# A change to a kernel

A Trainium2 kernel in Tile. Each change is traced through the code before it is run; then its result is given, and at the end why.

## The inputs

From the reference program:

~~~python
kernel_name = 'mk_adj_ffn_d2_adj_256_067d38'
~~~

The reference program's inputs, by name, type and shape:

~~~text
x: float32 [64, 256, 256]
adj: int32 [256, 256]
L0_gnn_W: float32 [256, 256]
L0_gnn_a: float32 [128]
L0_ffn_weight: float32 [256, 256]
L0_ffn_bias: float32 [256]
L1_gnn_W: float32 [256, 256]
L1_gnn_a: float32 [512, 1]
L1_ffn_router_w: float32 [8, 256]
L1_ffn_w1: float32 [8, 256, 256]
L1_ffn_b1: float32 [8, 256]
L1_ffn_w2: float32 [8, 256, 256]
L1_ffn_b2: float32 [8, 256]
~~~

## The kernel

This version passes the check below.

~~~python
import heapq
from contextlib import ExitStack
import concourse.bass as bass
import concourse.tile as tile
from concourse import mybir
from concourse._compat import with_exitstack
from concourse.masks import make_identity
F32 = mybir.dt.float32
I32 = mybir.dt.int32
AF = mybir.ActivationFunctionType
ALU = mybir.AluOpType
AX = mybir.AxisListType
P = 128
SLOT_ENGINES = [mybir.EngineType.SP, mybir.EngineType.PE, mybir.EngineType.DVE]
SYNC = mybir.DependencyQuery.ANY_SYNC
AFTER = mybir.DependencyInfo(mybir.DependencyClass.Sync, mybir.DependencyReason.DATA)
def rows_to_all(ap: bass.AP, n: int) -> bass.AP:
    return bass.AP(tensor=ap.tensor, offset=ap.offset, ap=[[0, P], [1, n]])
@with_exitstack
def kernel_body(
    ctx: ExitStack,
    tc: tile.TileContext,
    x: bass.AP,
    adj: bass.AP,
    w0: bass.AP,
    a0: bass.AP,
    wf: bass.AP,
    bf: bass.AP,
    w1g: bass.AP,
    a1g: bass.AP,
    router: bass.AP,
    w1: bass.AP,
    b1: bass.AP,
    w2: bass.AP,
    b2: bass.AP,
    out: bass.AP,
):
    nc = tc.nc
    B, N, D = x.shape
    E = router.shape[0]
    H = 4
    HD = D // H
    KT = D // P
    NT = N // P
    EPS = 1e-5
    SLOPE0, SLOPE1 = 0.2, 0.01
    CHUNKS = (4,) * 12 + (2,) * 6 + (1, 1)
    ROUTED = sum(CHUNKS)
    DENSE = B - ROUTED
    assert DENSE > 0
    NTC = max(CHUNKS) * NT
    PAIR = 2 * P
    CAP = ROUTED * NT * P // PAIR + 1
    ROW = D + 4
    TICKS = 3
    const = ctx.enter_context(tc.tile_pool(name="const", bufs=1))
    io = ctx.enter_context(tc.tile_pool(name="io", bufs=2))
    work = ctx.enter_context(tc.tile_pool(name="work", bufs=2))
    small = ctx.enter_context(tc.tile_pool(name="small", bufs=4))
    keep = ctx.enter_context(tc.tile_pool(name="keep", bufs=1))
    psum = ctx.enter_context(tc.tile_pool(name="psum", bufs=2, space=bass.MemoryType.PSUM))
    def bank(name, shape):
        t = psum.tile([P, 2 * D], F32, tag="bank", name=name, bufs=8)
        n = 1
        for s in shape:
            n *= s
        t = t[:, :n]
        if len(shape) == 2:
            t = t.rearrange("p (a b) -> p a b", a=shape[0])
        elif len(shape) == 3:
            t = t.rearrange("p (a b c) -> p a b c", a=shape[0], b=shape[1])
        return t
    x_rows = x.rearrange("b n d -> (b n) d")
    out_rows = out.rearrange("b n d -> (b n) d")
    def load_batch(b):
        t = io.tile([P, NT, D], F32, tag="xin", name=f"xin_{b}", bufs=6)
        nc.sync.dma_start(
            out=t, in_=x_rows[b * N : (b + 1) * N, :].rearrange("(t p) d -> p t d", p=P)
        )
        return t
    def load_blocks(b):
        t = io.tile([P, N // S, KT * S], F32, tag="xblk", name=f"xblk_{b}", bufs=3)
        for g in range(P // S):
            nc.sync.dma_start(
                out=t[g * S : (g + 1) * S],
                in_=x[b].rearrange("(c q) (g f) -> g q c f", q=S, g=P // S)[g],
            )
        return t
    S = 32
    def turned(dst, blocks):
        nc.vector.transpose(
            dst.rearrange("p k (c q) -> p k c q", q=S),
            blocks.rearrange("p c (a k) -> p k c a", k=KT),
        )
        return dst
    def by_block(ap):
        return ap.rearrange("p (a k) -> p k a", k=KT)
    AHEAD, BLOCKS_AHEAD = 3, 2
    ident = const.tile([P, P], F32, tag="ident", name="ident")
    make_identity(nc, ident)
    ones = const.tile([P, P], F32, tag="ones", name="ones")
    nc.vector.memset(ones, 1.0)
    mean_w = const.tile([P, P], F32, tag="mean_w", name="mean_w")
    nc.vector.memset(mean_w, 1.0 / D)
    mhalf = const.tile([P, 2 * NT], F32, tag="mhalf", name="mhalf")
    nc.vector.memset(mhalf, -0.5)
    masks = [
        const.tile([P, NT, N], F32, tag=f"mask{layer}", name=f"mask{layer}") for layer in range(2)
    ]
    def fill_mask(layer, op):
        mf = work.tile([P, NT, N], F32, tag="xT", name=f"maskf{layer}", bufs=4)
        nc.vector.tensor_scalar(mf, adj_i, 0.0, None, op0=op)
        yield 90
        pm = bank("pm", [NT, N])
        for t in range(NT):
            for j in range(NT):
                nc.tensor.transpose(
                    pm[:, j, t * P : (t + 1) * P], mf[:, t, j * P : (j + 1) * P], ident
                )
        nc.scalar.copy(masks[layer], pm)
    def center(w, cols):
        pc = bank("pc", [cols])
        for k in range(KT):
            nc.tensor.matmul(pc, mean_w, w[:, k, :], start=(k == 0), stop=(k == KT - 1))
        yield 90
        for k in range(KT):
            nc.vector.tensor_sub(w[:, k, :], w[:, k, :], pc)
    def gnn_weights(w, a, heads, slope, name):
        rows = lambda w, k: (
            w.rearrange("(p k) o -> k p o", k=KT) if heads > 1
            else w.rearrange("(k p) o -> k p o", k=KT)
        )[k]
        d = D // heads
        wx = const.tile([P, KT, heads, d + 3], F32, tag=name, name=name)
        for k in range(KT):
            nc.sync.dma_start(
                out=wx[:, k, :, :d],
                in_=rows(w, k).rearrange("p (h d) -> p h d", h=heads),
            )
        av = work.tile([P, 2, d], F32, tag="e" if heads > 1 else "x2", name=name + "_a",
            bufs=1 if heads > 1 else 4)
        nc.scalar.dma_start(out=av.rearrange("p s d -> p (s d)"), in_=rows_to_all(a, 2 * d))
        flat = wx.rearrange("p k h c -> p k (h c)")
        return flat, lambda: score_columns(wx, av, heads, slope, name)
    def score_columns(wx, av, heads, slope, name):
        d = D // heads
        flat = wx.rearrange("p k h c -> p k (h c)")
        nc.vector.tensor_scalar(av[:, 0, :], av[:, 0, :], 1.0 - slope, None, op0=ALU.mult)
        prods = []
        for k in range(KT):
            eng = nc.vector if heads > 1 and k == 0 else nc.gpsimd
            prod = work.tile(
                [P, 2, heads, d], F32, tag=("hp", "x1", "rel", "base")[k + (0 if heads > 1 else KT)],
                name=f"{name}_p{k}", bufs=2 if heads == 1 and k else 1,
            )
            for i, part in enumerate((1, 0)):
                eng.tensor_tensor(
                    prod[:, i], wx[:, k, :, :d],
                    av[:, part : part + 1, :].to_broadcast([P, heads, d]), ALU.mult,
                )
            prods.append(prod)
        yield 90
        for k, prod in enumerate(prods):
            nc.vector.tensor_reduce(
                wx[:, k, :, d : d + 2].rearrange("p h c -> p c h"), prod, AX.X, ALU.add
            )
        for k in range(KT):
            nc.vector.tensor_scalar(
                wx[:, k, :, d + 2 : d + 3], wx[:, k, :, d : d + 1], slope - 1.0, None,
                op0=ALU.mult,
            )
        yield 90
        yield from center(flat, heads * (d + 3))
    wx0, prepare0 = gnn_weights(w0, a0, H, SLOPE0, "wx0")
    adj_i = io.tile([P, NT, N], adj.dtype, tag="xr", name="adj_i", bufs=5)
    nc.scalar.dma_start(out=adj_i, in_=adj.rearrange("(t p) j -> p t j", p=P))
    xblk = {0: load_blocks(0)}
    xin = {0: load_batch(0)}
    for _ in prepare0():
        pass
    warm = small.tile([P, 1], F32, tag="warm", name="warm", bufs=1)
    nc.scalar.activation(warm, ones[:, :1], AF.Exp)
    for _ in fill_mask(0, ALU.is_gt):
        pass
    wx1, prepare1 = gnn_weights(w1g, a1g, 1, SLOPE1, "wx1")
    wf_in = work.tile([P, KT, D], F32, tag="xT", name="wf_in", bufs=4)
    xblk.update({b: load_blocks(b) for b in range(1, BLOCKS_AHEAD)})
    xin.update({b: load_batch(b) for b in range(1, AHEAD)})
    nc.scalar.dma_start(out=wf_in, in_=wf.rearrange("(t p) i -> p t i", p=P))
    wfT = const.tile([P, KT, D], F32, tag="wfT", name="wfT")
    bias_f = const.tile([P, D], F32, tag="bias_f", name="bias_f")
    nc.scalar.dma_start(out=bias_f, in_=rows_to_all(bf, D))
    def prepare_f():
        pw = bank("pw", [KT, D])
        for t in range(KT):
            for k in range(KT):
                nc.tensor.transpose(
                    pw[:, k, t * P : (t + 1) * P], wf_in[:, t, k * P : (k + 1) * P], ident
                )
        yield 5
        nc.scalar.copy(wfT, pw)
        yield 90
        yield from center(wfT, D)
        nc.vector.tensor_scalar(bias_f, bias_f, -1.0, None, op0=ALU.add)
    r_in = work.tile([E, D], F32, tag="base", name="r_in")
    nc.scalar.dma_start(out=r_in, in_=router)
    rT = const.tile([P, KT, E], F32, tag="rT", name="rT")
    def prepare_r():
        pr = bank("pr", [KT, E])
        for k in range(KT):
            nc.tensor.transpose(pr[:, k, :], by_block(r_in)[:, k], ident[:E, :E])
        nc.vector.tensor_copy(rT, pr)
    C_B1, WROW = KT * D, KT * D + 64
    WBUFS, XBUFS, YBUFS = 7, 5, 9
    wpack = tc.dram_tile([E, P, WROW], F32, name="wpack")
    w2s = const.tile([P, E, KT * D], F32, tag="w2s", name="w2s")
    b2s = const.tile([P, E, D], F32, tag="b2s", name="b2s")
    def pack_expert(e):
        wt = io.tile([P, WROW], F32, tag="we", name=f"wt_{e}", bufs=WBUFS)
        nc.vector.memset(wt[:, C_B1:], 0.0)
        nc.sync.dma_start(
            out=wt[:, :C_B1].rearrange("p (k f) -> p k f", k=KT),
            in_=w1[e].rearrange("(p k) f -> p k f", p=P),
        )
        nc.sync.dma_start(
            out=wt[:, C_B1 : C_B1 + KT], in_=b1[e].rearrange("(t p) -> p t", p=P)
        )
        nc.sync.dma_start(
            out=w2s[:, e, :].rearrange("p (k f) -> p k f", k=KT),
            in_=w2[e].rearrange("(k p) f -> p k f", p=P),
        )
        nc.sync.dma_start(out=b2s[:, e, :], in_=rows_to_all(b2[e], D))
        yield 90
        nc.sync.dma_start(out=wpack[e], in_=wt)
    xs_d = tc.dram_tile([(E * CAP + 1) * PAIR, ROW], F32, name="xs")
    fill = const.tile([P, 2, ROW], F32, tag="fill", name="fill")
    nc.gpsimd.memset(fill, 0.0)
    nc.gpsimd.iota(
        fill[:, :, D : D + 1].bitcast(I32), pattern=[[1, 2], [1, 1]], base=(B - 1) * N,
        channel_multiplier=2,
    )
    nc.vector.memset(fill[:, :, D + 1 : D + 2], -1.0)
    based = []
    def fill_spare():
        nc.sync.dma_start(
            out=xs_d[E * CAP * PAIR :, :].rearrange("(p t) c -> p t c", t=2), in_=fill
        )
        d = nc.sync.dma_start(
            out=out_rows[(B - 1) * N :, :].rearrange("(p t) c -> p t c", t=2), in_=fill[:, :, :D]
        )
        tc.add_to_no_dep_group("out", d.ins)
        based.append(d.ins)
        yield 90
    def once(work):
        work()
        return
        yield
    setup = [
        prepare_f, prepare1, lambda: fill_mask(1, ALU.not_equal), lambda: once(prepare_r)
    ]
    setup += [lambda e=e: pack_expert(e) for e in range(E)] + [fill_spare]
    tri = const.tile([P, P], F32, tag="tri", name="tri")
    nc.gpsimd.memset(tri, 0.0)
    nc.gpsimd.affine_select(
        out=tri, in_=tri, pattern=[[1, P]], base=0, channel_multiplier=-1,
        compare_op=ALU.is_gt, fill=-1.0,
    )
    def iota(shape, pattern, base, by_partition, name):
        t = const.tile([P] + shape, F32, tag=name, name=name)
        nc.gpsimd.iota(
            t, pattern=pattern, base=base, channel_multiplier=by_partition,
            allow_small_or_imprecise_dtypes=True,
        )
        return t
    JOBS = 2 * E
    em8 = iota([E], [[1, E]], -E, 0, "em8")
    jrow = iota([JOBS], [[1, JOBS]], 0, 0, "jrow")
    region = iota([E], [[CAP, E]], 0, 0, "region")
    scan_mask = const.tile([P, E, NTC], F32, tag="scan_mask", name="scan_mask")
    nc.vector.memset(scan_mask, 1.0)
    nc.vector.memset(scan_mask[:, :, 0:1], 0.0)
    half_done = []
    def norm_stats(src):
        stats = small.tile([P, NT, 6], F32, tag="stats", name="stats")
        if half_done:
            mv, rstd = half_done[0]
            at = NT
        else:
            mv = small.tile([P, 2 * NT, 2], F32, tag="mv", name="mv", bufs=4)
            rstd = small.tile([P, 2 * NT], F32, tag="rstd", name="rstd", bufs=5)
            half_done.append((mv, rstd))
            at = 0
        for t in range(NT):
            nc.vector.bn_stats(stats[:, t, :], src[:, t, :])
            nc.vector.bn_aggr(mv[:, at + t, :], stats[:, t, :])
        if at:
            finish_norms(2 * NT)
        return mv[:, at : at + NT, :], rstd[:, at : at + NT]
    def finish_norms(n):
        mv, rstd = half_done.pop()
        nc.gpsimd.tensor_scalar_add(rstd[:, :n], mv[:, :n, 1], EPS)
        nc.gpsimd.tensor_tensor(rstd[:, :n], rstd[:, :n], mhalf[:, :n], ALU.pow)
    def transposed(src, tag="xT", bufs=4, blocks=False):
        pt = bank("pt", [KT, N])
        for t in range(NT):
            for k in range(KT):
                nc.tensor.transpose(
                    pt[:, k, t * P : (t + 1) * P],
                    by_block(src[:, t, :])[:, k] if blocks else src[:, t, k * P : (k + 1) * P],
                    ident,
                )
        dst = work.tile([P, KT, N], F32, tag=tag, name="xT", bufs=bufs)
        nc.scalar.copy(dst, pt)
        return dst
    def projected(xT, wx, heads, rstd):
        d = D // heads
        pqs = []
        for t in range(NT):
            pq = bank("pq", [heads, d + 3])
            for k in range(KT):
                nc.tensor.matmul(
                    pq.rearrange("p h c -> p (h c)"), xT[:, k, t * P : (t + 1) * P], wx[:, k, :],
                    start=(k == 0), stop=(k == KT - 1),
                )
            pqs.append(pq)
        q = work.tile([P, NT, heads, d + 3], F32, tag=f"q{heads}", name="q",
                       bufs=3 if heads > 1 else 2)
        for t, pq in enumerate(pqs):
            nc.scalar.activation(
                q[:, t, :, d:], pq[:, :, d:], AF.Exp, scale=rstd[:, t : t + 1]
            )
        return q, pqs
    def scaled(q, pqs, heads, rstd):
        d = D // heads
        for t, pq in enumerate(pqs):
            nc.vector.scalar_tensor_tensor(
                q[:, t, :, :d], pq[:, :, :d], rstd[:, t : t + 1],
                q[:, t, :, d : d + 1].to_broadcast([P, heads, d]), op0=ALU.mult, op1=ALU.mult,
            )
    q1s = []
    for i in range(2):
        t = keep.tile([P, NT, D + 1], F32, tag=f"q1_{i}", name=f"q1_{i}")
        nc.gpsimd.memset(t[:, :, D:], 1.0)
        q1s.append(t)
    def projected1(xT, rstd, b):
        q = q1s[b % 2]
        pqs = []
        for t in range(NT):
            pq = bank("pq", [D + 3])
            for k in range(KT):
                nc.tensor.matmul(
                    pq, xT[:, k, t * P : (t + 1) * P], wx1[:, k, :],
                    start=(k == 0), stop=(k == KT - 1),
                )
            pqs.append(pq)
        ex = small.tile([P, NT, 3], F32, tag="ex1", name="ex1")
        for t, pq in enumerate(pqs):
            nc.scalar.activation(ex[:, t, :], pq[:, D:], AF.Exp, scale=rstd[:, t : t + 1])
            nc.scalar.activation(
                q[:, t, :D], pq[:, :D], AF.Copy, scale=rstd[:, t : t + 1]
            )
        me = work.tile([P, NT, N], F32, tag="me", name="me", bufs=1)
        for j in range(NT):
            nc.scalar.activation(me[:, j, :], masks[1][:, j, :], AF.Copy, scale=ex[:, j, 0:1])
        return q, ex, me
    def scores1(ex, me):
        pd = bank("pd", [N])
        for t in range(NT):
            nc.tensor.transpose(
                pd[:, t * P : (t + 1) * P], ex[:, t, 1:2].to_broadcast([P, P]), ident
            )
        z = work.tile([P, NT, N], F32, tag="z", name="z", bufs=6)
        for j in range(NT):
            nc.vector.scalar_tensor_tensor(
                z[:, j, :], pd, ex[:, j, 2:3], me[:, j, :], op0=ALU.max, op1=ALU.mult
            )
        return z
    def scores(q, heads, hs, mask, probs):
        d = D // heads
        pd = bank("pd", [len(hs), N])
        for i, h in enumerate(hs):
            for t in range(NT):
                nc.tensor.transpose(
                    pd[:, i, t * P : (t + 1) * P],
                    q[:, t, h, d + 1 : d + 2].to_broadcast([P, P]), ident,
                )
        for i, h in enumerate(hs):
            z = work.tile([P, NT, N], F32, tag="z", name="z", bufs=6)
            for j in range(NT):
                nc.vector.scalar_tensor_tensor(
                    z[:, j, :], pd[:, i, :], q[:, j, h, d + 2 : d + 3], mask[:, j, :],
                    op0=ALU.max, op1=ALU.mult,
                )
            probs.append(z)
    def attended(q, heads, probs):
        d = D // heads
        pvs = []
        for t in range(NT):
            pv = bank("pv", [heads, d + 1])
            for h, z in enumerate(probs):
                for j in range(NT):
                    nc.tensor.matmul(
                        pv[:, h, :], z[:, j, t * P : (t + 1) * P], q[:, j, h, : d + 1],
                        start=(j == 0), stop=(j == NT - 1),
                    )
            pvs.append(pv)
        rinv = small.tile([P, NT, heads], F32, tag=f"rinv{heads}", name="rinv")
        for t, pv in enumerate(pvs):
            nc.vector.reciprocal(rinv[:, t, :, None], pv[:, :, d : d + 1])
        return pvs, rinv
    def batch_layers(b, c0, xng, lg):
        xb = xblk.pop(b)
        if b + BLOCKS_AHEAD < B:
            xblk[b + BLOCKS_AHEAD] = load_blocks(b + BLOCKS_AHEAD)
        xT = turned(work.tile([P, KT, N], F32, tag="xT", name="xT", bufs=4), xb)
        yield 40
        x0 = xin.pop(b)
        if b + AHEAD < B:
            xin[b + AHEAD] = load_batch(b + AHEAD)
        _, rstd = norm_stats(x0)
        yield 20
        q, pqs = projected(xT, wx0, H, rstd)
        yield -28
        scaled(q, pqs, H, rstd)
        yield 10
        probs = []
        scores(q, H, range(0, 2), masks[0], probs)
        yield 10
        scores(q, H, range(2, 4), masks[0], probs)
        yield 50
        pvs, rinv = attended(q, H, probs)
        hp = work.tile([P, NT, D], F32, tag="hp", name="hp", bufs=1)
        early = b < EARLY
        for t, pv in enumerate(pvs):
            if early:
                for h in range(H):
                    nc.scalar.activation(
                        hp[:, t, h * HD : (h + 1) * HD], pv[:, h, :HD], AF.Copy,
                        scale=rinv[:, t, h : h + 1],
                    )
                continue
            nc.vector.tensor_tensor(
                hp[:, t, :].rearrange("p (h d) -> p h d", h=H), pv[:, :, :HD],
                rinv[:, t, :, None].to_broadcast([P, H, HD]), ALU.mult,
            )
        yield 5
        ex = work.tile([P, NT, D], F32, tag="e", name="e", bufs=1)
        nc.scalar.activation(ex, hp, AF.Exp)
        x1 = work.tile([P, NT, D], F32, tag="x1", name="x1", bufs=1)
        nc.vector.scalar_tensor_tensor(x1, hp, 0.0, x0, op0=ALU.max, op1=ALU.add)
        nc.vector.scalar_tensor_tensor(x1, ex, 1.0, x1, op0=ALU.min, op1=ALU.add)
        x1b = work.tile([P, NT, D], F32, tag="x1b", name="x1b", bufs=1)
        eng = nc.gpsimd if early else nc.vector
        eng.tensor_add(x1b, x1, bias_f[:, None, :].to_broadcast([P, NT, D]))
        yield 30
        _, rstd = norm_stats(x1)
        xT = transposed(x1)
        yield 70
        pf = bank("pf", [NT, D])
        for t in range(NT):
            for k in range(KT):
                nc.tensor.matmul(
                    pf[:, t, :], xT[:, k, t * P : (t + 1) * P], wfT[:, k, :],
                    start=(k == 0), stop=(k == KT - 1),
                )
        x2 = work.tile([P, NT, D], F32, tag="x2", name="x2", bufs=4)
        for t in range(NT):
            nc.vector.scalar_tensor_tensor(
                x2[:, t, :], pf[:, t, :], rstd[:, t : t + 1], x1b[:, t, :],
                op0=ALU.mult, op1=ALU.add,
            )
        _, rstd = norm_stats(x2)
        yield 60
        xT = transposed(x2)
        yield 20
        q, ex, me = projected1(xT, rstd, b)
        yield 25
        z = scores1(ex, me)
        yield 40
        pvs, rinv = attended(q[:, :, None, :], 1, [z])
        yield 5
        rel = work.tile([P, NT, D], F32, tag="rel", name="rel", bufs=1)
        for t, pv in enumerate(pvs):
            nc.scalar.activation(
                rel[:, t, :], pv[:, 0, :D], AF.Relu, scale=rinv[:, t, :]
            )
        yield 60
        nc.vector.tensor_add(x2, x2, rel)
        mv, rstd = norm_stats(x2)
        yield 15
        by = small.tile([P, 2, NT], F32, tag="by", name="by")
        nc.vector.scalar_tensor_tensor(
            by[:, 0], mv[:, :, 0], -1.0, rstd, op0=ALU.mult, op1=ALU.mult
        )
        nc.vector.tensor_scalar(by[:, 1], rstd, 1.0, None, op0=ALU.add)
        yield 50
        xe = keep.tile([P, NT, ROW], F32, tag="xng", name="xng", bufs=XNG)
        dense = b >= ROUTED
        base = work.tile([P, NT, D], F32, tag="dbase" if dense else "base", name="base")
        for t in range(NT):
            nc.scalar.activation(
                xe[:, t, :D], x2[:, t, :], AF.Identity, bias=by[:, 0, t : t + 1],
                scale=rstd[:, t : t + 1],
            )
        for t in range(NT):
            nc.scalar.activation(
                base[:, t, :], x2[:, t, :], AF.Identity, bias=by[:, 0, t : t + 1],
                scale=by[:, 1, t : t + 1],
            )
        nc.gpsimd.iota(
            xe[:, :, D : D + 1].bitcast(I32), pattern=[[P, NT], [1, 1]], base=b * N,
            channel_multiplier=1,
        )
        xng.append(xe)
        yield 55
        if not dense:
            d = nc.sync.dma_start(
                out=out_rows[b * N : (b + 1) * N, :].rearrange("(t p) d -> p t d", p=P), in_=base
            )
            tc.declare_no_dep(
                d.ins, query=SYNC, group="out", reason="no row is added to before its chunk has been sent"
            )
            tc.add_to_no_dep_group("out", d.ins)
            based.append(d.ins)
            nc.sync.nop()
        xT = transposed(xe[:, :, :D], *(("xTd", DENSE) if dense else ()), blocks=True)
        yield 45 if early else 35
        pl = bank("pl", [NT, E])
        for t in range(NT):
            for k in range(KT):
                nc.tensor.matmul(
                    pl[:, t, :], xT[:, k, t * P : (t + 1) * P], rT[:, k, :],
                    start=(k == 0), stop=(k == KT - 1),
                )
        nc.vector.tensor_copy(lg[:, c0 : c0 + NT, :], pl)
        if dense:
            dense_batch[b] = dict(base=base, xT=xT)
    XNG = 8
    EARLY = 16
    dense_batch = {}
    def whole(out, in_):
        big = 1.5 * 2.0**23
        nc.vector.tensor_scalar(out, in_, big, None, op0=ALU.add)
        nc.vector.tensor_scalar(out, out, -big, None, op0=ALU.add)
    def chunk_tile(shape, name, c, bufs=2, dt=F32):
        return keep.tile([P] + shape, dt, tag=name, name=f"{name}_{c}", bufs=bufs)
    def top_two(c, nt, lg, first):
        rt = lambda shape, name: chunk_tile(shape, name, c)
        vec, tt = nc.vector, nc.vector.tensor_tensor
        emb = em8[:, None, :].to_broadcast([P, nt, E])
        ohs, tops, lcur = rt([2, nt, E], "ohs"), [], lg
        for k in range(2):
            top = rt([nt], f"top{k}")
            vec.tensor_reduce(top, lcur, AX.X, ALU.max)
            eq = rt([nt, E], "eq")
            tt(eq, lcur, top[:, :, None].to_broadcast([P, nt, E]), ALU.is_equal)
            tt(eq, eq, emb, ALU.mult)
            least = rt([nt], "least") if k else first
            vec.tensor_reduce(least, eq, AX.X, ALU.min)
            oh = ohs[:, k]
            tt(oh, emb, least[:, :, None].to_broadcast([P, nt, E]), ALU.is_equal)
            if k == 0:
                lcur = rt([nt, E], "l2")
                vec.scalar_tensor_tensor(lcur, oh, -3.0e38, lg, op0=ALU.mult, op1=ALU.add)
            tops.append(top)
        ed = rt([nt], "ed")
        tt(ed, tops[1], tops[0], ALU.subtract)
        return ohs, ed
    def two_weights(less, second, ed):
        nc.vector.tensor_scalar(less, ed, 1.0, None, op0=ALU.add)
        nc.vector.reciprocal(less, less)
        nc.vector.tensor_tensor(second, ed, less, ALU.mult)
        nc.vector.tensor_tensor(less, less, second, ALU.subtract)
    rows = [keep.tile([P, E], F32, tag="rows", name="rows")]
    nc.vector.tensor_scalar(rows[0], region, float(PAIR), None, op0=ALU.mult)
    used = keep.tile([P, E], F32, tag="used", name="used")
    nc.vector.tensor_copy(used, region)
    shift = keep.tile([P, E + 1], F32, tag="shift", name="shift")
    nc.vector.memset(shift, float(E * CAP))
    def allot(c, n, last):
        rt = lambda shape, name, bufs=2, dt=F32: chunk_tile(shape, name, c, bufs, dt)
        vec, tt = nc.vector, nc.vector.tensor_tensor
        full = rt([E], "full")
        vec.tensor_scalar(
            full, rows[0], 1.0 / PAIR, ((PAIR - 1.0 if last else 0.0) - (PAIR - 1.0) / 2) / PAIR,
            op0=ALU.mult, op1=ALU.add,
        )
        whole(full, full)
        wait = rt([E], "wait")
        tt(wait, full, used, ALU.subtract)
        ends = rt([E], "ends")
        vec.tensor_tensor_scan(ends, ones[:, :E], wait, 0.0, ALU.mult, ALU.add)
        start = rt([E], "start")
        tt(start, ends, wait, ALU.subtract)
        tt(shift[:, :E], used, start, ALU.subtract)
        took = rt([E], "took")
        vec.tensor_scalar(took, start, -1.0, float(n), op0=ALU.mult, op1=ALU.add)
        vec.scalar_tensor_tensor(took, took, 0.0, wait, op0=ALU.max, op1=ALU.min)
        tt(used, used, took, ALU.add)
        step = rt([E], "step")
        tt(step, shift[:, 1:], shift[:, :E], ALU.subtract)
        yield
        past = rt([n, E], "past")
        tt(
            past, ends[:, None, :].to_broadcast([P, n, E]),
            jrow[:, :n, None].to_broadcast([P, n, E]), ALU.is_le,
        )
        ef = rt([n], "ef", 8)
        vec.tensor_reduce(ef, past, AX.X, ALU.add)
        ids = rt([2, n], "ids", 8, I32)
        vec.tensor_scalar(ids[:, 0], ef, float(E - 1), None, op0=ALU.min)
        vec.tensor_scalar(ef, ef, float(E - 1), float(-E), op0=ALU.min, op1=ALU.add)
        tt(past, past, step[:, None, :].to_broadcast([P, n, E]), ALU.mult)
        pair_of = rt([n], "pair_of")
        vec.tensor_reduce(pair_of, past, AX.X, ALU.add)
        vec.scalar_tensor_tensor(
            pair_of, pair_of, shift[:, 0:1], jrow[:, :n], op0=ALU.add, op1=ALU.add
        )
        vec.tensor_scalar(ids[:, 1], pair_of, float(E * CAP), None, op0=ALU.min)
        yield ids, ef
    WHY = "counts of at most E (E - 1 at most), and a pair of the regions or the spare one"
    GROUP = 8
    def expert_pair(j, n, ids, ef, regs, needs):
        i = j % GROUP
        upto = min(j + GROUP, n)
        if i == 0:
            _, regs["e"] = nc.values_load_multi_w_load_instructions(
                ids[0:1, 0, j:upto], engines=[mybir.EngineType.SP], min_val=0, max_val=E - 1,
                skip_runtime_bounds_check_because=WHY,
            )
            _, regs["t"] = nc.values_load_multi_w_load_instructions(
                ids[0:1, 1, j:upto], engines=[mybir.EngineType.SP], min_val=0, max_val=E * CAP,
                skip_runtime_bounds_check_because=WHY,
            )
        e_sp, t_sp = regs["e"][i], regs["t"][i]
        xr = io.tile([P, PAIR // S, KT * S], F32, tag="xr", name="xr", bufs=XBUFS)
        loads = [
            nc.sync.dma_start(
                out=xr[g * S : (g + 1) * S],
                in_=xs_d.rearrange("(t c q) f -> t q c f", c=PAIR // S, q=S)[
                    bass.ds(t_sp, 1), :, :, g * KT * S : (g + 1) * KT * S
                ].rearrange("t q c f -> (t q) c f"),
            )
            for g in range(P // S)
        ]
        xt = small.tile([P, 2, ROW - D], F32, tag="xt", name="xt", bufs=14)
        loads.append(
            nc.sync.dma_start(
                out=xt,
                in_=xs_d.rearrange("(t k p) c -> t p k c", p=P, k=2)[
                    bass.ds(t_sp, 1), :, :, D:
                ].rearrange("t p k c -> (t p) k c"),
            )
        )
        for load in loads:
            tc.add_to_no_dep_group("rows", load.ins)
            for name in needs:
                tc.add_manual_dep(
                    load.ins, name, AFTER, reason="any sent row may lie in the pair"
                )
        yield 90
        we = io.tile([P, WROW], F32, tag="we", name="we", bufs=WBUFS)
        nc.sync.dma_start(
            out=we, in_=wpack[bass.ds(e_sp, 1), :, :].rearrange("e p c -> (e p) c")
        )
        yield 95 if more else 75
        xT = turned(work.tile([P, KT, PAIR], F32, tag="sT", name="sT", bufs=3), xr)
        w = small.tile([P, 2], F32, tag="w", name="w", bufs=12)
        yield 30
        yield 30
        hT = hidden(xT, we)
        yield -65
        nc.vector.scalar_tensor_tensor(
            w[:, :, None], xt[:, :, 1:2], ef[:, j : j + 1], xt[:, :, 2:3],
            op0=ALU.is_equal, op1=ALU.mult,
        )
        nc.vector.tensor_tensor(w[:, :, None], w[:, :, None], xt[:, :, 3:4], ALU.add)
        yield 80
        if i == 0:
            _, regs["x"] = nc.values_load_multi_w_load_instructions(
                ids[0:1, 0, j:upto], engines=[mybir.EngineType.PE, mybir.EngineType.DVE],
                min_val=0, max_val=E - 1, skip_runtime_bounds_check_because=WHY,
            )
        y = result(hT, bass.ds(regs["x"][i], 1))
        yield 2
        for t in range(2):
            nc.scalar.activation(y[:, t, :], y[:, t, :], AF.Copy, scale=w[:, t : t + 1])
        scatters.append((y, xt))
    def hidden(xT, we):
        ph = bank("ph", [KT, PAIR])
        for f in range(KT):
            for k in range(KT):
                nc.tensor.matmul(
                    ph[:, f, :], we[:, k * D + f * P : k * D + (f + 1) * P], xT[:, k, :],
                    start=(k == 0), stop=(k == KT - 1),
                )
        hT = work.tile([P, KT, PAIR], F32, tag="hT", name="hT", bufs=5)
        for f in range(KT):
            nc.scalar.activation(
                hT[:, f, :], ph[:, f, :], AF.Gelu, bias=we[:, C_B1 + f : C_B1 + f + 1]
            )
        return hT
    def product(hT, e):
        py = bank("py", [2, D])
        for t in range(2):
            for f in range(KT):
                nc.tensor.matmul(
                    py[:, t, :], hT[:, f, t * P : (t + 1) * P],
                    w2s[:, e, f * D : (f + 1) * D].rearrange("p e c -> p (e c)"),
                    start=(f == 0), stop=(f == KT - 1),
                )
        return py
    def result(hT, e):
        py = product(hT, e)
        y = io.tile([P, 2, D], F32, tag="y", name="y", bufs=YBUFS)
        nc.vector.tensor_add(y, py, b2s[:, e, :].to_broadcast([P, 2, D]))
        return y
    scatters, added = [], []
    def scatter():
        y, xt = scatters.pop(0)
        before = added[-2:] + based
        based.clear()
        for t in range(2):
            d = nc.gpsimd.indirect_dma_start(
                out=out_rows, out_offset=bass.IndirectOffsetOnAxis(
                    ap=xt[:, t, 0:1].bitcast(I32), axis=0
                ),
                in_=y[:, t, :], in_offset=None, compute_op=ALU.add,
            )
            nc.gpsimd.nop()
            tc.declare_no_dep(
                d.ins, query=SYNC, group="out", keep=before,
                reason="the rows of a pair are all different",
            )
            for ins in before:
                tc.add_manual_dep(d.ins, ins.name, AFTER, reason="added to before")
            tc.add_to_no_dep_group("out", d.ins)
            added.append(d.ins)
    def dense_expert(e):
        yield 90
        we = io.tile([P, WROW], F32, tag="we", name="we", bufs=WBUFS)
        nc.sync.dma_start(out=we, in_=wpack[e])
        yield 40
        for b in range(ROUTED, B):
            own = dense_batch[b]
            yield 35
            hT = hidden(own["xT"], we)
            yield -85
            py = product(hT, slice(e, e + 1))
            for t in range(NT):
                for add in (py[:, t, :], b2s[:, e, :]):
                    nc.vector.scalar_tensor_tensor(
                        own["base"][:, t, :], add, own["w"][:, t, e : e + 1],
                        own["base"][:, t, :], op0=ALU.mult, op1=ALU.add,
                    )
            if e == E - 1:
                begin(store_dense(b), 99)
    def store_dense(b):
        own = dense_batch[b]
        yield 99
        while b == B - 1 and (scatters or len(added) < 2 * PAIRS):
            yield 99
        d = nc.sync.dma_start(
            out=out_rows[b * N : (b + 1) * N, :].rearrange("(t p) d -> p t d", p=P),
            in_=own["base"],
        )
        before = added[-2:] + based if b == B - 1 else []
        tc.declare_no_dep(
            d.ins, query=SYNC, group="out", keep=before,
            reason="no row is added to here, or every add is in their chain",
        )
        for ins in before:
            tc.add_manual_dep(d.ins, ins.name, AFTER, reason="filling rows were added here")
        tc.add_to_no_dep_group("out", d.ins)
        nc.sync.nop()
    active = []
    waiting, dense_jobs = [], []
    sent = []
    def begin(job, rank):
        active.append([rank, len(order), job])
        order.append(job)
    order, order_steps = [], []
    def send(xe, at):
        d = nc.gpsimd.indirect_dma_start(
            out=xs_d[: E * CAP * PAIR, :],
            out_offset=bass.IndirectOffsetOnAxis(ap=at, axis=0), in_=xe, in_offset=None,
        )
        tc.declare_no_dep(
            d.ins, query=SYNC, group="rows", reason="sent rows are all different, and none is in a full pair"
        )
        tc.add_to_no_dep_group("rows", d.ins)
        sent.append(d.ins.name)
        nc.gpsimd.nop()
    def later(rank, *phases):
        yield rank
        while more and order_steps[-1] % TICKS not in phases:
            yield rank
    def route(c, row0, nt, n, last, xng, lg):
        rt = lambda shape, name, bufs=2, dt=F32: chunk_tile(shape, name, c, bufs, dt)
        vec, tt = nc.vector, nc.vector.tensor_tensor
        yield -90
        tail = rt([nt, 3], "tail")
        ohs, ed = top_two(c, nt, lg, tail[:, :, 0])
        m = rt([E, nt], "m")
        tt(m.rearrange("p e t -> p t e"), ohs[:, 0], ohs[:, 1], ALU.add)
        spread = nt == NTC
        yield from later(90, *((0,) if spread else (1, 2)))
        mf = m.rearrange("p e t -> p (e t)")
        pp = bank("pp", [2, E, nt])
        nc.tensor.matmul(pp[:, 0].rearrange("p e t -> p (e t)"), tri, mf, start=True, stop=True)
        nc.tensor.matmul(pp[:, 1].rearrange("p e t -> p (e t)"), ones, mf, start=True, stop=True)
        both = rt([2, E, nt], "both")
        vec.tensor_copy(both, pp)
        pre, tot = both[:, 0], both[:, 1]
        nc.scalar.activation(ed, ed, AF.Exp)
        tt(tot[:, :, 0], tot[:, :, 0], rows[0], ALU.add)
        run = rt([E, nt], "run")
        if nt == NTC:
            vec.tensor_tensor_scan(
                run.rearrange("p e t -> p (e t)"), scan_mask.rearrange("p e t -> p (e t)"),
                tot.rearrange("p e t -> p (e t)"), 0.0, ALU.mult, ALU.add,
            )
        else:
            for e in range(E):
                vec.tensor_tensor_scan(
                    run[:, e, :], ones[:, :nt], tot[:, e, :], 0.0, ALU.mult, ALU.add
                )
        rows[0] = run[:, :, nt - 1]
        tt(pre, pre, run, ALU.add)
        if spread:
            yield from later(90, 2)
        tt(
            ohs, ohs, pre.rearrange("p e t -> p t e")[:, None].to_broadcast([P, 2, nt, E]),
            ALU.mult,
        )
        posf = rt([2, nt], "posf")
        vec.tensor_reduce(posf, ohs, AX.X, ALU.add)
        pos = rt([2, nt], "pos", 4, I32)
        vec.tensor_copy(pos, posf)
        yield from later(90, *((0,) if spread else (1, 2)))
        two_weights(tail[:, :, 1], tail[:, :, 2], ed)
        for i, xe in enumerate(xng):
            vec.tensor_copy(xe[:, :, D + 1 :], tail[:, i * NT : (i + 1) * NT, :])
        parts = allot(c, n, False)
        if n and not spread:
            next(parts)
            ids, ef = next(parts)
        if last:
            ends_at = rt([E], "ends_at", 2, I32)
            vec.tensor_copy(ends_at, rows[0])
        yield 95
        mark = len(sent)
        for t in range(nt):
            for k in range(2):
                send(xng[t // NT][:, t % NT, :], pos[:, k, t : t + 1])
            if n and spread and t in (1, 4):
                ids, ef = next(parts) or (None, None)
            if not last:
                yield 95
            elif t % 2:
                yield 95
        needs = sent[mark:]
        if n:
            regs = {}
            waiting.extend(
                lambda j=j: expert_pair(j, n, ids, ef, regs, needs) for j in range(n)
            )
        if last:
            parts = allot(c + 1, FLUSH, True)
            next(parts)
            ids2, ef2 = next(parts)
            _, ends_sp = nc.values_load_multi_w_load_instructions(
                ends_at[0:1, :], engines=[mybir.EngineType.SP], min_val=0,
                max_val=(E * CAP - 1) * PAIR, skip_runtime_bounds_check_because="rows of a region",
            )
            filled = []
            for e in range(E):
                d = nc.sync.dma_start(
                    out=xs_d[bass.ds(ends_sp[e], PAIR), :].rearrange("(p t) c -> p t c", t=2),
                    in_=fill,
                )
                tc.declare_no_dep(
                    d.ins, query=SYNC, group="rows", reason="filling rows lie behind an expert's last row"
                )
                tc.add_to_no_dep_group("rows", d.ins)
                filled.append(d.ins.name)
                nc.sync.nop()
            yield 95
            regs2 = {}
            waiting.extend(
                lambda j=j: expert_pair(j, FLUSH, ids2, ef2, regs2, filled)
                for j in range(FLUSH)
            )
    def route_dense(b, lg):
        c = len(CHUNKS) + 1 + b - ROUTED
        ohs, ed = top_two(c, NT, lg, chunk_tile([NT], "first", c))
        yield 75
        nc.scalar.activation(ed, ed, AF.Exp)
        two = chunk_tile([2, NT], "two", c)
        two_weights(two[:, 0], two[:, 1], ed)
        nc.vector.tensor_tensor(two[:, 0], two[:, 0], two[:, 1], ALU.add)
        w = chunk_tile([NT, E], "wd", c, DENSE)
        nc.vector.tensor_tensor(
            ohs, ohs, two[:, :, :, None].to_broadcast([P, 2, NT, E]), ALU.mult
        )
        nc.vector.tensor_tensor(w, ohs[:, 0], ohs[:, 1], ALU.add)
        dense_batch[b]["w"] = w
        if b == B - 1:
            dense_jobs.extend(lambda e=e: dense_expert(e) for e in range(E))
    FLUSH = 2 * (E - 1)
    PAIRS = ROUTED * NT + E - 1
    def jobs():
        b = done = taken = 0
        for c, nb in enumerate(CHUNKS + (1,) * DENSE):
            nt = nb * NT
            lg = keep.tile([P, nt, E], F32, tag="lg", name=f"lg_{c}", bufs=7)
            xng = []
            row0 = b * N
            done += nt
            n = max(done - (E - 1) - taken, 0) if b < ROUTED else 0
            taken += n
            for i in range(nb):
                def job(b=b, c=c, i=i, nb=nb, nt=nt, n=n, lg=lg, xng=xng, row0=row0):
                    yield from batch_layers(b, i * NT, xng, lg)
                    if i == nb - 1:
                        if b >= ROUTED:
                            yield 65
                            yield from route_dense(b, lg)
                        else:
                            yield from route(c, row0, nt, n, b == ROUTED - 1, xng, lg)
                yield job()
                b += 1
    batches = jobs()
    step, more, credit = 2, True, 0.0
    DRAIN_AT, QUIET = TICKS * (B - 4), TICKS * B + 17
    SETUP_AT = 4
    with tc.manual_schedule():
        while more or active or waiting or dense_jobs or scatters:
            phase = step % TICKS
            if phase == 2 and more:
                nxt = next(batches, None)
                more = nxt is not None
                if more:
                    begin(nxt, 25)
            if step >= SETUP_AT and setup:
                begin(setup.pop(0)(), 90)
            if step >= QUIET:
                if waiting and len(scatters) < 3:
                    begin(waiting.pop(0)(), 90)
            elif phase == 1:
                credit = min(credit + 3.0, 2.0 if step < DRAIN_AT else 3.0)
                while waiting and credit >= 1.0:
                    credit -= 1.0
                    begin(waiting.pop(0)(), 90)
            if dense_jobs and step % DENSE == 0:
                begin(dense_jobs.pop(0)(), 90)
            if scatters:
                def one():
                    scatter()
                    return
                    yield
                begin(one(), 97)
            order_steps.append(step)
            queue = [(a[0], a[1], a) for a in active]
            heapq.heapify(queue)
            while queue:
                *_, entry = heapq.heappop(queue)
                if half_done and entry[0] > 75:
                    finish_norms(NT)
                entry[0] = next(entry[2], None)
                if entry[0] is not None and entry[0] < 0:
                    entry[0] = -entry[0]
                    heapq.heappush(queue, (entry[0], entry[1], entry))
            if half_done:
                finish_norms(NT)
            active[:] = [a for a in active if a[0] is not None]
            step += 1
_INS = [
    "x", "adj", "L0_gnn_W", "L0_gnn_a", "L0_ffn_weight", "L0_ffn_bias", "L1_gnn_W", "L1_gnn_a",
    "L1_ffn_router_w", "L1_ffn_w1", "L1_ffn_b1", "L1_ffn_w2", "L1_ffn_b2",
]
_OUTS = [((64, 256, 256), "float32")]
def kernel(**inputs):
    import numpy as _np
    import concourse.bacc as _bacc
    import concourse.tile as _tile
    from concourse import mybir as _mybir
    from concourse.bass_utils import run_bass_kernel_spmd as _run
    nc = _bacc.Bacc("TRN2", target_bir_lowering=False, num_devices=1)
    arrays, args = {}, []
    for name in _INS:
        a = _np.ascontiguousarray(inputs[name])
        arrays[f"in_{name}_dram"] = a
        args.append(
            nc.dram_tensor(
                f"in_{name}_dram", a.shape, _mybir.dt.from_np(a.dtype), kind="ExternalInput"
            ).ap()
        )
    for i, (shape, dtype) in enumerate(_OUTS):
        dt = _mybir.dt.from_np(_np.dtype(dtype))
        args.append(nc.dram_tensor(f"out_{i}_dram", shape, dt, kind="ExternalOutput").ap())
    with _tile.TileContext(nc) as tc:
        kernel_body(tc, *args)
    r = _run(nc, [arrays], core_ids=[0])
    got = tuple(r.results[0][f"out_{i}_dram"] for i in range(len(_OUTS)))
    return got[0]
~~~

## The check

Each version is built for the chip and then run in the instruction-level simulator with its race detector on. The run must end, and the outputs must be finite and agree with the reference within bounds. A version can fail by a data race, a semaphore race, a deadlock, NaN or inf, wrong values, a read of memory that it has not written, or a refusal by the build. The simulator fills memory that was never written with NaN and refuses most reads of bytes that still belong to an earlier tile. Tile gives a tile its slot at its first write; tiles of one tag take their slots in the order in which the code first writes them, while other ready work may be reordered; a deadlock over slots is found when the kernel is built.

## Change 1, to the kernel above

~~~diff
--- before.py
+++ after.py
@@ -44,7 +44,7 @@
     NT = N // P
     EPS = 1e-5
     SLOPE0, SLOPE1 = 0.2, 0.01
-    CHUNKS = (4,) * 12 + (2,) * 6 + (1, 1)
+    CHUNKS = (4,) * 12 + (2,) * 5 + (1, 1, 1)
     ROUTED = sum(CHUNKS)
     DENSE = B - ROUTED
     assert DENSE > 0
@@ -211,7 +211,7 @@
             nc.tensor.transpose(pr[:, k, :], by_block(r_in)[:, k], ident[:E, :E])
         nc.vector.tensor_copy(rT, pr)
     C_B1, WROW = KT * D, KT * D + 64
-    WBUFS, XBUFS, YBUFS = 7, 5, 9
+    WBUFS, XBUFS, YBUFS = 7, 5, 7
     wpack = tc.dram_tile([E, P, WROW], F32, name="wpack")
     w2s = const.tile([P, E, KT * D], F32, tag="w2s", name="w2s")
     b2s = const.tile([P, E, D], F32, tag="b2s", name="b2s")
@@ -804,15 +804,20 @@
         m = rt([E, nt], "m")
         tt(m.rearrange("p e t -> p t e"), ohs[:, 0], ohs[:, 1], ALU.add)
         spread = nt == NTC
-        yield from later(90, *((0,) if spread else (1, 2)))
+        if spread:
+            yield from later(45, 1)
+        else:
+            yield from later(90, 1, 2)
         mf = m.rearrange("p e t -> p (e t)")
         pp = bank("pp", [2, E, nt])
         nc.tensor.matmul(pp[:, 0].rearrange("p e t -> p (e t)"), tri, mf, start=True, stop=True)
         nc.tensor.matmul(pp[:, 1].rearrange("p e t -> p (e t)"), ones, mf, start=True, stop=True)
+        nc.scalar.activation(ed, ed, AF.Exp)
+        if spread:
+            yield 90
         both = rt([2, E, nt], "both")
         vec.tensor_copy(both, pp)
         pre, tot = both[:, 0], both[:, 1]
-        nc.scalar.activation(ed, ed, AF.Exp)
         tt(tot[:, :, 0], tot[:, :, 0], rows[0], ALU.add)
         run = rt([E, nt], "run")
         if nt == NTC:
@@ -827,8 +832,9 @@
                 )
         rows[0] = run[:, :, nt - 1]
         tt(pre, pre, run, ALU.add)
+        two_weights(tail[:, :, 1], tail[:, :, 2], ed)
         if spread:
-            yield from later(90, 2)
+            yield 90
         tt(
             ohs, ohs, pre.rearrange("p e t -> p t e")[:, None].to_broadcast([P, 2, nt, E]),
             ALU.mult,
@@ -837,8 +843,8 @@
         vec.tensor_reduce(posf, ohs, AX.X, ALU.add)
         pos = rt([2, nt], "pos", 4, I32)
         vec.tensor_copy(pos, posf)
-        yield from later(90, *((0,) if spread else (1, 2)))
-        two_weights(tail[:, :, 1], tail[:, :, 2], ed)
+        if not spread:
+            yield from later(90, 1, 2)
         for i, xe in enumerate(xng):
             vec.tensor_copy(xe[:, :, D + 1 :], tail[:, i * NT : (i + 1) * NT, :])
         parts = allot(c, n, False)
~~~

### Trace

1. The hunks, in order.
 - `CHUNKS` goes from twelve 4s, six 2s and two 1s to twelve 4s, five 2s and three 1s. It feeds `ROUTED`, `DENSE`, `CAP`, `PAIRS`, the chunk sizes, the tags `xTd`, `wd`, `dbase`, and the DRAM tile `xs`.
 - `YBUFS` 9 to 7: tag `y` in pool `io`.
 - `route`, first wait: a spread chunk takes `later(45, 1)` instead of `later(90, 0)`.
 - `route`: the Exp on `ed` moves ahead of the copy out of `pp`, with a `yield 90` between for spread chunks. This touches one PSUM bank of tag `bank`.
 - `route`: `two_weights` moves ahead of the `pos` computation; the wait `later(90, 2)` becomes `yield 90`.
 - `route`: the last wait is kept only for chunks that are not spread.

2. Numbers, with x of shape 64 x 256 x 256 (N = 256 and D = 256 follow from the output shape and residual adds). KT = NT = 2. Before: 48 + 12 + 2 = 62 routed, DENSE = 2. After: 48 + 10 + 3 = 61 routed, DENSE = 3. `CAP` = 61*2*128//256 + 1 = 62. `len(CHUNKS)` is 20 both times. `NTC` stays 8.

3. Do the pair counts still agree? `n` sums to `done - (E-1)` = 122 - (E-1), and `FLUSH` adds 2(E-1), giving 122 + E - 1. `PAIRS = ROUTED * NT + E - 1` is the same number, so the `while` in `store_dense` can end. Region capacity: an expert can receive at most 61*256 rows = 61 pairs, plus one for filling: 62 = `CAP`. Closed.

4. Space. `y` is [P, 2, D] fp32, 2 KiB per partition; two fewer give back 4096 bytes. `xTd` is asked for with `("xTd", DENSE)`, one more of 2048 bytes. `wd` grows by one NT*E fp32 tile, far below 1 KiB. Growth is negative, so nothing new is refused for space.

5. Do seven `y` slots suffice? A `y` is written in `result` and read by the two scatters. One scatter is begun per step at rank 97 when `scatters` is non-empty, and `waiting` jobs start at most 3 per TICKS = 3 steps; past `QUIET` the guard is `len(scatters) < 3`. The scatter that frees an old `y` is issued before much later `y` writes. A shortage would make a write wait on DMAs already issued. No cycle is visible.

6. `route` for a spread chunk. Does `pp` live safely over the new `yield 90`? The two matmuls write it, both with `start=True` to disjoint columns and `stop=True`. The Trainium skill (PSUM page) says a first matmul clears bits, not data, so `pp[:, 0]` keeps its values. The bank is read one step later by `vec.tensor_copy(both, pp)`. Other banks held over a step at the same time are the two `pv` of the second attention (`yield 5`). Three of eight held leaves five circulating. No deadlock here.

7. `ed` order. `top_two` writes `ed`; Exp on ScalarE now precedes the yield; `two_weights(tail[:, :, 1], tail[:, :, 2], ed)` follows it in program order, and Tile tracks the read after write. `tail` columns 1 and 2 are written before `vec.tensor_copy(xe[:, :, D + 1 :], tail...)`. For a small chunk the order is Exp, copy, `two_weights`, likewise right. `first` is column 0 and is not touched.

8. `rows[0]` chain. Chunk c sets `rows[0] = run[:, :, nt - 1]` before chunk c + 1 reads it: spread chunks are 4 batches, 12 steps apart, and the path after the scores is now shorter, not longer. `allot` for chunk c reads `rows[0]` after its own assignment, two steps later. The `later(45, 1)` loop tests `order_steps[-1] % TICKS`, which takes value 1 every third step. It ends.

9. The dense tiles with DENSE = 3: batches 61, 62 and 63. What lives until the dense experts run?
 - `w = chunk_tile([NT, E], "wd", c, DENSE)`: three slots.
 - `xT` of tag `xTd`, `DENSE` slots: three.
 - `base = work.tile([P, NT, D], F32, tag="dbase" if dense else "base", name="base")`: no `bufs`, so the pool's count holds: `work = ... bufs=2`. Two slots for three tiles.

10. Does the third `dbase` have to be live together with the first? `dense_batch[b] = dict(base=base, xT=xT)` stores each. `base` of 61 is read and written by `own["base"][:, t, :]` in every `dense_expert(e)`, e = 0 .. E-1, then by the DMA in `store_dense(61)`. So it is released only after expert E-1 and that store.

11. When are those instructions issued? `dense_jobs.extend(...)` runs only under `if b == B - 1` in `route_dense`, thus after `batch_layers(63)` has issued everything, its `nc.scalar.activation(base[:, t, :], x2[:, t, :], AF.Identity, ...)` included. First writes on tag `dbase`: 61 takes slot 0, 62 takes slot 1, 63 needs a release. The release of 61 lies behind the dense experts.

12. Could the dense work for 61 run ahead of the write of base 63? The body is under `tc.manual_schedule()`, and every expert's `hidden` needs a Gelu on ScalarE, the queue on which the base-63 activation stands earlier. The Trainium skill (PSUM page) states that ScalarE's queue is strict FIFO. The base-63 activation waits for the release of base 61; that release waits for a Gelu behind it in the queue. That is a cycle.

13. Should the scheduler instead let ready work pass: each expert handles 61, 62, 63 in order. The DVE update for 63 with expert 0 needs base 63, and its `py` bank stays held. Each further expert leaves one more `py` held, and the 63 updates must pile up through expert E-2 before base 61 is free. Expert 0's update for 63 also keeps its DVE position ahead of expert 1's update of base 61 unless reordered. Also, `dense_jobs` themselves are created from 63's routing. The manual order makes this escape implausible.

14. With DENSE = 2 the same tag had two tiles in two slots, which agrees with the earlier kernel passing. Remaining places: `step % DENSE` only paces job starts; `store_dense(b)` for 61 and 62 keeps `before = []`, and those rows are never scattered to; the filling rows aim at batch 63, whose store still waits on the chain.

15. Weighing. The routing moves and the smaller `YBUFS` close. The `dbase` tag has two slots for three tiles live at once, and the third's first write precedes in program order every instruction that could free the first. This is certain on the printed order and is met while slots are assigned, before any value is computed. The forecast is a slot deadlock, found when the kernel is built.

Verdict before the run: it deadlocks (chance of passing: 4 in 100).

### Result

The version deadlocked.

~~~text
DeadlockException: Deadlock detected!
Tile base_19470 (needed by I-19473, InstActivation from kernel.py::506) is waiting for a slot of tag 'dbase' of pool 'work' (bufs=2); all of that tag's slots are held by base_18961, base_19226.
Tile we_19831 (needed by I-19832, InstDMACopy from kernel.py::663) is waiting for a slot of tag 'we' (without tag= or offset=, a tile's tag is its name) of pool 'io' (bufs=7); all of that tag's slots are held by we_19455, we_19457, we_19459, we_19645, we_19647, we_19649, we_19747.
If the tiles on a line above must be live at the same time, raise bufs= for their tag or give some of them another tag.
  line 1008, in kernel: with _tile.TileContext(nc) as tc:
~~~

## Trying a fix

Steps 9 to 12 found it: base_19470 is the third dense base, for batch 63, while base_18961 and base_19226, for 61 and 62, hold both slots of `dbase` (bufs=2). The `we_19831` line, with seven of seven held, is likely work stuck behind that activation.

~~~diff
--- before.py
+++ after.py
@@ -497,5 +497,8 @@
         xe = keep.tile([P, NT, ROW], F32, tag="xng", name="xng", bufs=XNG)
         dense = b >= ROUTED
-        base = work.tile([P, NT, D], F32, tag="dbase" if dense else "base", name="base")
+        base = work.tile(
+            [P, NT, D], F32, tag="dbase" if dense else "base", name="base",
+            bufs=DENSE if dense else 2,
+        )
         for t in range(NT):
             nc.scalar.activation(
~~~

Three `dbase` slots hold the three dense bases, so the write for batch 63 needs no release; `base` keeps two. The new slot takes 2048 bytes per partition and the third `xTd` another 2048, exactly the 4096 that `YBUFS` gives back. Only the small third `wd` is added to the total of the kernel that passed. Remaining risks are that narrow margin, the seven `we` slots, and the moved routing, untested so far. Chance of passing: 83 in 100.

The patched version passed the check.

The run confirms that three `dbase` slots remove the build's cycle and that the result fits and agrees with the reference; it was not run on a chip. The `we` wait ended without more `we` slots, as a consequence would. The patch cures the fault and gives up no part of the change. No other place needs mending: `xTd` and `wd` already name `DENSE`. No run tested the routing moves alone.

## Why change 1 failed

Tiles of one tag share the slots that `bufs` gives, and one more first write waits until an earlier tile's last use is over. Where that use is issued later and depends on the waiting tile's write, or, as here under `tc.manual_schedule()`, on work that stands behind that write in an engine's queue, the build cannot order them. Before the change, `DENSE` equalled the default of pool `work`, so the missing `bufs=` did no harm.

On a chip. The build stops while the instructions are being ordered, so no program exists and nothing reaches a chip.

The trace in hindsight. The forecast was right, and by the real cause. Steps 9 to 12 decided it.

Step 8 is false twice. "the path after the scores is now shorter": after 18 positive yields from phase 2, a spread chunk reaches the tail copy four steps after `top_two`, before and after the change. "two steps later": in a spread chunk the first `next(parts)` comes three steps after `rows[0]` is set, and in a small chunk one.

Step 13 rested on a guess about reordering, "implausible"; the message settles it. The patched version keeps `YBUFS` at 7 and the routing moves and passes, which settles for the check the doubts of steps 5 to 8.

To carry over. When a change raises a count such as `DENSE`, list every tile kept once per counted item and compare its slots with the new count, above all a tile whose number of slots is the pool's default while its siblings name the count.
